# Rescheduling of the start-up phase and first main-loop trip of a two-layer graph-network kernel: batch 1 row staging, merged weight sums, batch 1 degrees, batch 2 front end

A Trainium2 kernel in Tile, reviewed for correctness before it was run.

## The reference

~~~python
import numpy as np
import jax
import jax.numpy as jnp
def _softmax(x, axis=-1):
    return jax.nn.softmax(x, axis=axis)
def _gelu(x):
    return jax.nn.gelu(x, approximate=True)
def _silu(x):
    return jax.nn.silu(x)
def _sigmoid(x):
    return jax.nn.sigmoid(x)
def _layernorm(x, axis=-1, eps=1e-5):
    m = jnp.mean(x, axis=axis, keepdims=True)
    v = jnp.var(x, axis=axis, keepdims=True)
    return (x - m) / jnp.sqrt(v + eps)
def _scatter_add(tgt, idx, src, axis=0):
    return tgt.at[idx].add(src)
def _segment_sum(src, seg, n):
    return jax.ops.segment_sum(src, seg, n)
kernel_name = 'mk_adj_preln_d2_adj_512_aa432c'
def setup_inputs(seed: int = 0):
    np.random.seed(seed)
    _w = jnp.asarray
    def _rec_inputs():
        import jax
        import jax.numpy as jnp
        _gk = jax.random.key(seed)
        x = -0.0003929 + 0.9999 * jax.random.normal(jax.random.fold_in(_gk, 1), (32, 512, 512), jnp.float32)
        _w = (1.0 + jnp.arange(512, dtype=jnp.float32)) ** -0.5
        _w = _w / _w.mean()
        _pij = jnp.clip(0.03125 * _w[:, None] * _w[None, :], 0.0, 1.0)
        _a = jax.random.uniform(jax.random.fold_in(_gk, 2), (32, 512, 512)) < _pij
        _a = jnp.logical_or(_a, jnp.eye(512, dtype=bool))
        _af = _a.astype(jnp.float32)
        _af = _af * jax.random.uniform(jax.random.fold_in(_gk, 3), (32, 512, 512), jnp.float32, 0.05, 1)
        adj = _af
        _nm = jnp.ones((32, 512), dtype=bool)
        nodemask = jnp.where(_nm, 1.0, 0.0).astype(jnp.float32)
        return x, adj, nodemask
    x, adj, nodemask = _rec_inputs()
    def _L0_gnn_setup():
        import jax, jax.numpy as jnp
        import numpy as np
        EPS = 1e-06
        key = jax.random.key(seed)
        k1, k2, k3 = jax.random.split(key, 3)
        B, N, F, O = (8, 4096, 512, 512)
        x = jax.random.normal(k1, (B, N, F), dtype=jnp.float32)
        adj = jax.random.uniform(k2, (B, N, N), dtype=jnp.float32)
        W = jax.random.normal(k3, (O, 2 * F), dtype=jnp.float32) * (1.0 / np.sqrt(2 * F))
        return {'x': x, 'adj': adj, 'W': W}
    _L0_gnn_all = _L0_gnn_setup()
    _L0_gnn_in = {k: v for k, v in _L0_gnn_all.items() if k in ('W', )}
    del _L0_gnn_all
    def _L1_gnn_setup():
        import jax, jax.numpy as jnp
        import numpy as np
        B, N, IN_DIM, ATT_DIM = (2, 8192, 512, 512)
        key = jax.random.key(seed)
        k1, k2, k3, k4 = jax.random.split(key, 4)
        X = jax.random.normal(k1, (B, N, IN_DIM), dtype=jnp.float32)
        adj = jax.random.uniform(k2, (B, N, N), dtype=jnp.float32)
        mask = jnp.ones((B, N), dtype=jnp.float32)
        Wqk = jax.random.normal(k3, (IN_DIM, 2 * ATT_DIM), dtype=jnp.float32) / np.sqrt(IN_DIM)
        Wv = jax.random.normal(k4, (IN_DIM, IN_DIM), dtype=jnp.float32) / np.sqrt(IN_DIM)
        return {'X': X, 'adj': adj, 'mask': mask, 'Wqk': Wqk, 'Wv': Wv}
    _L1_gnn_all = _L1_gnn_setup()
    _L1_gnn_in = {k: v for k, v in _L1_gnn_all.items() if k in ('Wqk', 'Wv', )}
    del _L1_gnn_all
    return {
        "x": x,
        "adj": adj,
        "nodemask": nodemask,
        "L0_gnn_W": _L0_gnn_in["W"],
        "L1_gnn_Wqk": _L1_gnn_in["Wqk"],
        "L1_gnn_Wv": _L1_gnn_in["Wv"],
    }
def reference(x, adj, nodemask, L0_gnn_W, L1_gnn_Wqk, L1_gnn_Wv):
    import jax
    import jax.numpy as jnp
    def _L0_gnn_ref(x, adj, W):
        import jax, jax.numpy as jnp
        import numpy as np
        EPS = 1e-06
        deg = jnp.sum(adj, axis=-1, keepdims=True)
        agg = jnp.einsum('bij,bjf->bif', adj, x) / jnp.maximum(deg, EPS)
        cat = jnp.concatenate([x, agg], axis=2)
        out = jnp.einsum('bnf,of->bno', cat, W)
        return jax.nn.relu(out)
    def _L1_gnn_ref(X, adj, mask, Wqk, Wv):
        import jax, jax.numpy as jnp
        import numpy as np
        B, N, IN_DIM, ATT_DIM = (2, 8192, 512, 512)
        qk = X @ Wqk
        q, k = jnp.split(qk, 2, axis=-1)
        v = X @ Wv
        att_dim = q.shape[-1]
        inv_scale = 1.0 / jnp.sqrt(jnp.float32(att_dim))
        k_m = k * mask[:, :, None]
        agg = jnp.einsum('bij,bjd->bid', adj, k_m)
        w = inv_scale * mask * jnp.einsum('bid,bid->bi', q, agg)
        L = jax.nn.softmax(w, axis=1)[:, :, None] * v
        return L
    h = jnp.maximum(_layernorm(x, axis=-1), 0.0)
    x = x + _L0_gnn_ref(h, adj, L0_gnn_W)
    h = jnp.maximum(_layernorm(x, axis=-1), 0.0)
    x = x + _L1_gnn_ref(h, adj, nodemask, L1_gnn_Wqk, L1_gnn_Wv)
    return x
~~~

## The kernel before

This version passed the check below.

Parts that the change does not touch are left out, as marked.

~~~python
import math
from contextlib import ExitStack
import concourse.bass as bass
import concourse.tile as tile
from concourse import mybir
from concourse.bass import ts
from concourse.masks import make_identity
from concourse._compat import with_exitstack
from concourse.bass_isa import ReduceOp
F32 = mybir.dt.float32
AF = mybir.ActivationFunctionType
ALU = mybir.AluOpType
AX = mybir.AxisListType
P = 128
DEG_EPS = 1e-6
LN_EPS = 1e-5
@with_exitstack
def kernel_body(
    ctx: ExitStack,
    tc: tile.TileContext,
    x: bass.AP,
    adj: bass.AP,
# ... lines 23 to 27 left out
):
    nc = tc.nc
    B, N, F = x.shape
    C = N // P
    H = F // 2
    Q = 4
    R = 32
    assert N == F == 512 and w0.shape[0] == F and wv.shape[1] == F and B > 3
    scale = 1.0 / math.sqrt(wqk.shape[1] // 2)
    const = ctx.enter_context(tc.tile_pool(name="const", bufs=1))
    big = ctx.enter_context(tc.tile_pool(name="big", bufs=1))
    small = ctx.enter_context(tc.tile_pool(name="small", bufs=2))
    dram = ctx.enter_context(tc.tile_pool(name="dram", bufs=2, space=bass.MemoryType.DRAM))
    ps_m = ctx.enter_context(tc.tile_pool(name="ps_m", bufs=6, space=bass.MemoryType.PSUM))
    ps_r = ctx.enter_context(tc.tile_pool(name="ps_r", bufs=2, space=bass.MemoryType.PSUM))
    LEFT = {1: 0, 2: 1, 3: 2, 4: 3, 5: 4, 6: 5, 7: 6}
    RIGHT = {1: 0, 2: 2, 3: 3, 4: 1, 5: 4, 6: 5, 7: 6}
    LEFT_IN = {1: 0, 2: 2, 3: 1, 4: 3, 5: 4, 6: 5, 7: 6}
    PLACE = {2: 0, 3: 1, 4: 2, 7: 3, 1: 4, 6: 5, 5: 6}
    AT = {p: j for j, p in PLACE.items()}
    ORDER = [1, 2, 6, 5, 7, 3, 4]
    def slots(tag, bufs, name, pool=None):
        return (pool or big).tile([P, 7, 2, H], F32, tag=tag, bufs=bufs, name=name)
    def block(name):
        return big.tile([P, 2, H], F32, tag="tmp", bufs=4, name=name)
    def mm_tile(name):
        return ps_m.tile([P, 2, H], F32, tag="m", name=name)
    def seed_tile(name):
        return ps_r.tile([P, 2, H], F32, tag="r", name=name)
# ... lines 57 to 74 left out
    def block_product(k, p, lt, rt, first):
        right = rt(k)
        for rc in range(2):
            for dk in range(2):
# ... lines 79 to 85 left out
                )
    def product(name, terms, place, finish, seed=False, sooner=False):
        def m(k, p, first):
            for n, (lt, rt) in enumerate(terms):
# ... lines 90 to 153 left out
    def half_tile(name):
        return big.tile([P, 2, 512], F32, tag="n", bufs=2, name=name)
# ... lines 156 to 159 left out
    def exchange(src, name, t=None, queues=one_queue):
        if t is None:
            t = big.tile([P, 8, P], F32, tag="s", bufs=2, name=name)
# ... lines 163 to 167 left out
    mhalf = const.tile([P, C], F32, name="mhalf")
    nc.vector.memset(mhalf, -0.5)
    X, AT_, DEG, W, Y, H1M, H1T, U, TV, HT = ({} for _ in range(10))
    def xu_tile(name):
        return big.tile([P, C * 512], F32, tag="xu", bufs=2, name=name)
    def room_x(b):
        t = xu_tile(f"xu_{b}")
        X[b] = t.rearrange("p (c f) -> p c f", c=C)
        U[b] = t.rearrange("p (k i f) -> p k i f", k=4, i=2)
    def load_x(b):
        room_x(b)
        load_rows(X[b], x[b])
    def norm_tiles(name):
        k = name[0]
        mv = small.tile([P, C, 2], F32, tag=f"mv{k}", name=f"mv{name}")
        rstd = small.tile([P, C], F32, tag=f"rstd{k}", name=f"rstd{name}")
        nmr = small.tile([P, C], F32, tag=f"nmr{k}", name=f"nmr{name}")
        return mv, rstd, nmr
    def statistics(src, t, c, name):
        st = small.tile([P, 6], F32, tag="st", bufs=4, name=f"st{name}_{c}")
        nc.vector.bn_stats(st, src)
        nc.vector.bn_aggr(t[0][:, c, :], st)
    def variance(t, a=0, b=C):
        mv, rstd, nmr = t
        nc.vector.tensor_scalar(rstd[:, a:b], mv[:, a:b, 1], LN_EPS, None, op0=ALU.add)
        nc.gpsimd.tensor_tensor(rstd[:, a:b], rstd[:, a:b], mhalf[:, a:b], op=ALU.pow)
    def shift(t, a=0, b=C):
        mv, rstd, nmr = t
        nc.vector.scalar_tensor_tensor(
# ... lines 197 to 200 left out
    def scratch(tag, name):
        return dram.tile([C, P, 512], F32, tag=tag, name=name)
    def halves(d):
        return d.rearrange("(h c) (q r) j -> h (c q) r j", h=2, q=Q)
    class Turned:
        def __init__(self, tag, b):
            self.d = scratch(f"d{tag}", f"d{tag}_{b}")
            self.tag, self.b = tag, b
            self.s = {}
        def read(self, h):
            self.s[h] = exchange(halves(self.d)[h], f"s{self.tag}_{self.b}_{h}")
        def turn(self, h, dst):
            o = dst[:, 2 * h:2 * h + 2, :, :].rearrange("p a b (k r) -> p k (a b) r", r=R)
            nc.vector.transpose(o, self.s.pop(h).rearrange("p k (c r) -> p k c r", r=R))
# ... lines 215 to 217 left out
    class FrontH:
        def __init__(self, b):
# ... lines 220 to 222 left out
            self.n = {}
        def load(self, h, t=None):
            self.n[h] = half_tile(f"n_{self.b}_{h}") if t is None else t
            half_rows(self.n[h], x[self.b], h)
        def stats(self, c):
            statistics(self.n[c // 2][:, c % 2, :], self.t, c, f"0_{self.b}")
        def write(self, c):
            v = self.n[c // 2][:, c % 2, :]
            normalize(v, v, self.t, c)
            nc.sync.dma_start(out=self.to.d[c], in_=v)
        def turn(self, h):
            self.to.turn(h, HT.get(self.b, hT))
        def sums(self, i):
            left_sums(of(HT.get(self.b, hT)))[i]()
    class FrontA:
        def __init__(self, b):
            self.b = b
            self.to = Turned("aT", b)
            DEG[b] = small.tile([P, C], F32, tag="deg", bufs=4, name=f"deg_{b}")
            self.rdeg = small.tile([P, C], F32, tag="rdeg", name=f"rdeg_{b}")
            self.n = {}
        def load(self, h):
            self.n[h] = half_tile(f"a_{self.b}_{h}")
            half_rows(self.n[h], adj[self.b], h)
        def sum(self, c):
            v = self.n[c // 2][:, c % 2, :]
            nc.scalar.activation(v, v, AF.Copy, accum_out=DEG[self.b][:, c:c + 1])
        def degrees(self, h):
            v = DEG[self.b][:, 2 * h:2 * h + 2]
            nc.vector.tensor_scalar(v, v, DEG_EPS, None, op0=ALU.max)
            nc.vector.reciprocal(self.rdeg[:, 2 * h:2 * h + 2], v)
        def factor(self):
            W[self.b] = small.tile([P, C], F32, tag="wd", bufs=3, name=f"wd_{self.b}")
            nc.gpsimd.tensor_tensor(W[self.b], DEG[self.b], mraw[:, :, self.b], op=ALU.mult)
        def write(self, c):
            v = self.n[c // 2][:, c % 2, :]
            nc.scalar.activation(v, v, AF.Copy, scale=self.rdeg[:, c:c + 1])
            nc.sync.dma_start(out=self.to.d[c], in_=v)
        def turn(self, h):
            if h == 0 and self.b not in AT_:
                AT_[self.b] = slots("aT", 1, f"aT_{self.b}")
            self.to.turn(h, AT_[self.b])
        def sums(self, i):
            left_sums(of(AT_[self.b]))[i]()
    class FrontH1:
        def __init__(self, b):
# ... lines 269 to 271 left out
            self.x1 = dram.tile([P, 2048], F32, tag="dx1", name=f"dx1_{b}")
            self.raw = {}
        def stats(self, c):
            statistics(X[self.b][:, c, :], self.t, c, f"1_{self.b}")
        def keep(self):
            nc.sync.dma_start(out=self.x1, in_=X[self.b].rearrange("p c f -> p (c f)"))
        def rows(self, c):
            return H1M[self.b][:, 2 * (c // 2):2 * (c // 2) + 2, c % 2, :]
        def write(self, c, t=None):
            if c == 0:
                H1M[self.b] = slots("yh", 1, f"h1m_{self.b}")
            self.raw[c] = self.rows(c) if t is None else t
            normalize(self.raw[c], X[self.b][:, c, :].rearrange("p (a f) -> p a f", a=2), self.t, c)
            nc.sync.dma_start(out=self.to.d[c].rearrange("p (a f) -> p a f", a=2), in_=self.raw[c])
        def mask(self, c):
            nc.scalar.activation(self.rows(c), self.raw[c], AF.Copy, scale=mraw[:, c, self.b:self.b + 1])
        def masked_sums(self, i):
            right_sums(of(H1M[self.b]))[i]()
        def turn(self, h):
            if h == 0:
                H1T[self.b] = big.tile([P, 7, 7, P], F32, tag="h1T", bufs=1, name=f"h1T_{self.b}")
            for a in range(2):
                self.to.turn_slot(h, a, H1T[self.b][:, 2 * h + a, 0:4, :].rearrange("p i f -> p (i f)"))
        def sums(self, i):
            left_sums(lambda s: H1T[self.b][:, s, 0:4, :])[i]()
        def inner_sums(self, i):
            swap = {0: 0, 1: 2, 2: 1, 3: 3, 4: 4, 5: 5, 6: 6}
            left_sums(lambda n: H1T[self.b][:, :, swap[n], :])[i]()
    class Stream:
        def __init__(self):
            self.d = dram.tile([7, P, 2, H], F32, tag="dw1", bufs=1, name="dw1")
            self.tiles = []
            self.n = 0
        def load(self):
            k = ORDER[self.n % 7]
            t = big.tile([P, 2, H], F32, tag="w1", bufs=4, name=f"w1_{self.n}")
# ... lines 308 to 325 left out
    def layer0_out(b, w1):
        def place(r, c):
            return block(f"o_{b}_{r}{c}")
        def finish(r, c, o, p, s):
# ... lines 330 to 333 left out
            nc.vector.scalar_tensor_tensor(dst, p, 0.0, dst, op0=ALU.max, op1=ALU.add)
        return product(f"o_{b}", [(HT.get(b, hT), w1), (AT_[b], right(Y[b]))], place, finish)
    def layer1_u(b):
        return product(f"u_{b}", [(AT_[b], right(H1M[b]))], *into(U[b]), seed=b + 1 == B)
    def layer1_tv(b):
        t = TV[b] = tv
        left = H1T[b]
        def m(k, banks, first):
            for half in ((2, 1), (3, 0)):
                for n in half:
                    if first:
                        banks[n] = (seed_tile if n < 2 and k != 1 else mm_tile)(f"ptv_{b}_{k}_{n}")
                    for i, p in enumerate(range(2 * n, min(2 * n + 2, 7))):
                        j = AT[p]
# ... lines 348 to 356 left out
        def part(o, n):
            first = [0, 4, 8, 10][n] + (2 if n < 2 else 3) * (o % 2)
            return t[:, o // 2, :, first:first + min(2, 7 - 2 * n), :].rearrange("p w b f -> p w (b f)")
        def parts(k, banks, first, use):
            for half in m(k, banks, first):
                yield
                for n in half:
                    use(n, banks[n][:, :, 0:P * min(2, 7 - 2 * n)])
        def keep(o):
            return lambda n, p: copy(part(o, n), p)
        def plus(o):
            return lambda n, p: add(part(o, n), p, part(o, n))
        pp, pr, pq, m5 = {}, {}, {}, {}
        def keep5(n, p):
            m5[n] = block(f"m5_tv_{b}_{n}")[:, :, 0:P * min(2, 7 - 2 * n)]
            copy(m5[n], p)
        yield from parts(1, pp, True, keep(0))
        yield from parts(2, pr, True, plus(0))
        yield from parts(6, pp, False, keep(1))
        yield from parts(5, pq, True, keep5)
        yield from parts(7, pp, False, lambda n, p: add(part(3, n), p, m5[n]))
        yield from parts(3, pq, False, plus(1))
        yield from parts(4, pp, False, keep(2))
    def layer1_one(b, which):
        t = TV[b] = tv
# ... lines 382 to 406 left out
        def parts(k, banks, first, use):
            for n in m(k, banks, first):
                yield
                use(n, like(n, banks[n]))
        def keep(o):
            return lambda n, p: copy(part(o, n), p)
        def plus(o):
            return lambda n, p: add(part(o, n), p, part(o, n))
        pp, pr, pq, m5 = {}, {}, {}, {}
        def keep5(n, p):
            m5[n] = like(n, block(f"m5_w_{which}_{b}_{n}").rearrange("p a f -> p (a f)"))
            copy(m5[n], p)
        yield from parts(1, pp, True, keep(0))
        yield from parts(2, pr, True, plus(0))
        yield from parts(6, pp, False, keep(1))
        yield from parts(5, pq, True, keep5)
        yield from parts(7, pp, False, lambda n, p: add(part(3, n), p, m5[n]))
        yield from parts(3, pq, False, plus(1))
        yield from parts(4, pp, False, keep(2))
    def whole(b, which):
        lt = H1T[b][:, :, 0:4, :].rearrange("p s (d r) f -> p s d (r f)", d=2)
# ... lines 428 to 430 left out
    def layer1_t(b):
# ... lines 432 to 434 left out
        def finish(r, c, o, p, s):
            p = p.rearrange("p a (i f) -> p a i f", i=2)
            if s is None:
                copy(rows(r, c), p)
            else:
                add(rows(r, c), p, s.rearrange("p a (i f) -> p a i f", i=2))
        return product(f"t_{b}", [whole(b, 0)], lambda r, c: rows(r, c).rearrange("p a i f -> p a (i f)"), finish, seed=True)
    def layer1_v(b, post):
        lt, rt = whole(b, 1)
# ... lines 444 to 475 left out
    class Post:
        def __init__(self, b, f1):
            self.b, self.f1 = b, f1
            self.acc = small.tile([P, C], F32, tag="acc", name=f"acc_{b}")
            self.w = small.tile([P, C], F32, tag="w", name=f"w_{b}")
            self.e = small.tile([P, C], F32, tag="e", name=f"e_{b}")
            self.sm = small.tile([P, C], F32, tag="sm", name=f"sm_{b}")
            for n in ("top", "gtop", "ntop", "es", "gs", "rs"):
                setattr(self, n, small.tile([P, 1], F32, tag=n, name=f"{n}_{b}"))
            self.n = {}
        def recombine(self, i, rows, which, on=None):
            def s(j):
                p = PLACE[j]
                first, step = (4 + p, 3) if p >= 4 else (4 * (p // 2) + p % 2, 2)
                t = TV[self.b][:, :, which, first:first + step + 1:step, :]
                return t if rows is None else t[:, rows]
            o, x1, x2 = [(2, 1, 2), (1, 1, 6), (5, 1, 5), (3, 5, 3), (6, 1, 7), (7, 5, 7), (4, 6, 4)][i]
            add(s(o), s(x1), s(x2), on)
# ... lines 494 to 504 left out
        def maximum(self):
            nc.gpsimd.partition_all_reduce(self.gtop, self.top, channels=P, reduce_op=ReduceOp.max)
        def shift(self):
            nc.vector.tensor_scalar(self.ntop, self.gtop, -1.0, None, op0=ALU.mult)
        def exponents(self):
            nc.scalar.activation(self.e, self.w, AF.Exp, bias=self.ntop)
        def row_sum(self):
            nc.vector.tensor_reduce(self.es, self.e, AX.X, ALU.add)
            nc.gpsimd.partition_all_reduce(self.gs, self.es, channels=P, reduce_op=ReduceOp.add)
        def weights(self):
            nc.vector.reciprocal(self.rs, self.gs)
            nc.vector.tensor_scalar(self.sm, self.e, self.rs, None, op0=ALU.mult)
# ... lines 517 to 521 left out
        def add_x1(self, h):
            nc.gpsimd.dma_start(out=self.half(h), in_=self.f1.x1[:, ts(h, 1024)], accum_op=ALU.add)
        def load_x1(self):
            self.o = xu_tile(f"out_{self.b}").rearrange("p (c f) -> p c f", c=C)
            nc.sync.dma_start(out=self.o.rearrange("p c f -> p (c f)"), in_=self.f1.x1)
        def plus(self, r, c, v):
            for a in range(2):
# ... lines 529 to 532 left out
        def store_block(self, r, c):
            for q, dst in enumerate(by_rows(out[self.b])):
                (nc.scalar if q % 2 else nc.sync).dma_start(
                    out=dst[:, 2 * r:2 * r + 2, ts(c, H)], in_=self.o[q * R:(q + 1) * R, 2 * r:2 * r + 2, ts(c, H)]
                )
# ... lines 538 to 541 left out
    wide = const.tile([P, 14, 2, H], F32, name="wide")
    w2R, hT = wide[:, 0:7], wide[:, 7:14]
    tv = const.tile([P, 2, 2, 14, P], F32, name="tv")
# ... lines 545 to 561 left out
    mraw = const.tile([P, C, B], F32, name="mraw")
# ... lines 563 to 571 left out
    def keep_chunk(dst, c, name, by=copy):
        by(
            dst[:, 2 * (c // 2):2 * (c // 2) + 2, :, ts(c % 2, P)],
            held.pop((name, c)).rearrange("p (a b i) -> p a b i", a=2, b=2),
        )
    FH, FA, F1 = {}, {}, {}
    stream = Stream()
    mv_shape = [P, 7, 7, 2, P]
    def mv_tile(name):
        return big.tile(mv_shape, F32, tag="mv", bufs=1, name=name)
    def start():
        late = big.tile([P, 7, 7, P], F32, tag="h1T", bufs=1, name="late").rearrange("p s i f -> p (s i f)")
        identity = held["identity"] = late[:, 5120:5248]
        make_identity(nc, identity)
        still = late[:, 5248:5248 + 512]
        nc.vector.memset(still, 0.0)
        mv = mv_tile("mv")
        room = mv.rearrange("p s i a f -> p (s i a f)")
        spread = tv.rearrange("p r w n f -> p (r w n f)")
        HT[1] = spread[:, 3584:7168].rearrange("p (s b f) -> p s b f", s=7, b=2)
        w1R = spread[:, 0:3584].rearrange("p (s b f) -> p s b f", s=7, b=2)
        def rows16(n):
            return room[:, n:n + 2048].rearrange("p (k f) -> p k f", f=P)
        sq, sk, s1 = rows16(0), rows16(2048), rows16(7168)
        wk_rows = weight_source(wqk[:, F:2 * F])
        wq_rows = wqk[:, 0:F].rearrange("(q c r) j -> c q r j", q=Q, c=C)
        exchange(wk_rows[0:8], "swk_0", sk[:, 0:8], two_queues)
        for d in range(C):
            exchange(wq_rows[d], f"swq_{d}", sq[:, 4 * d:4 * d + 4], two_queues)
        exchange(wk_rows[8:16], "swk_1", sk[:, 8:16], two_queues)
        room_x(0)
        for h in range(2):
            half_rows(X[0][:, 2 * h:2 * h + 2, :], x[0], h, two_queues)
        s2 = []
        for h in range(2):
            s2.append(exchange(weight_source(w0[:, F:2 * F])[8 * h:8 * h + 8], f"sw2_{h}", None, two_queues))
        fa = FA[0] = FrontA(0)
        fa.load(0)
        fa.load(1)
        exchange(weight_source(w0[:, 0:F]), "sw1", s1)
        fh = FH[1] = FrontH(1)
        for h in range(2):
            fh.load(h, room[:, 9216 + 1024 * h:9216 + 1024 * (h + 1)].rearrange("p (c f) -> p c f", c=2))
        wqT = late[:, 0:2048].rearrange("p (c f) -> p c f", c=C)
        wkT = late[:, 2048:4096].rearrange("p (c f) -> p c f", c=C)
        mask_sb, mask_by = late[:B, 4096:4608], late[:B, 4608:5120]
        nc.sync.dma_start(out=mask_sb, in_=nodemask)
        wvN = xu_tile("wvN").rearrange("p (c f) -> p c f", c=C)
        load_rows(wvN, wv)
        spare = mm_tile("spare").rearrange("p a f -> p (a f)")
        for n in range(5):
            nc.tensor.matmul(spare, still[:, 0:P], still, start=True, stop=True)
        t = norm_tiles("0_0")
        h0 = hT
        def chunk(c):
            return block(f"h_{c}").rearrange("p a f -> p (a f)")
        v = {}
        def normal(c):
            v[c] = chunk(c)
            nc.scalar.activation(
                in_order(v[c]), natural(X[0][:, c, :]), AF.Relu, scale=t[1][:, c:c + 1], bias=t[2][:, c:c + 1]
            )
        def multiply(d, h):
            if h == 0:
                held["m", d] = mm_tile(f"pm_{d}")
            for a in range(C):
                nc.tensor.matmul(
                    held["m", d][:, h, :], wqT[:, a, ts(d, P)], wkT[:, a, ts(h, H)],
                    start=(a == 0), stop=(a == C - 1), skip_group_check=True,
                )
        def place(d, which, src):
            nc.scalar.activation(
                mv[:, 2 * (d // 2):2 * (d // 2) + 2, 2 * (d % 2):2 * (d % 2) + 2, which, :],
                src.rearrange("p (a b f) -> p a b f", a=2, b=2), AF.Copy, scale=1.0 if which else scale,
            )
        def place_m(d):
            place(d, 0, held["m", d].rearrange("p a f -> p (a f)"))
        turn_natural(sk[:, 0:8], 0, wkT)
        for d in range(C):
            turn_ordered(sq[:, 4 * d:4 * d + 4], d, wqT)
        turn_natural(sk[:, 8:16], 1, wkT)
        for h in range(2):
            for c in (2 * h, 2 * h + 1):
                statistics(X[0][:, c, :], t, c, "0_0")
            variance(t, 2 * h, 2 * h + 2)
            shift(t, 2 * h, 2 * h + 2)
        for h in range(2):
            for k in range(2):
# ... lines 660 to 682 left out
        def scale_a(c):
            rows[c] = block(f"a_{c}").rearrange("p a f -> p (a f)")
            nc.scalar.activation(
                in_order(rows[c]), natural(fa.n[c // 2][:, c % 2, :]), AF.Copy, scale=fa.rdeg[:, c:c + 1]
            )
        p = Plan()
        p.at(0, r2[0])
        for c in range(2, 4):
            p.at(0, turn_chunk, Later(v, c), c, "h")
            p.at(0, keep_chunk, h0, c, "h", copy if c == 2 else nc.vector.tensor_copy)
        p.at(0, l0[0])
        p.at(0, r2[2])
        p.at(0, l0[2])
        for f in (r2[1], l0[1], r2[3], l0[3]):
            p.at(1, f)
        p.at(1, fa.sum, 0)
        p.at(1, fa.sum, 1)
        p.at(2, fa.degrees, 0)
        p.at(2, fa.sum, 2)
        p.at(2, fa.sum, 3)
        p.at(3, fa.degrees, 1)
        r1 = right_sums(of(w1R))
        for h in range(2):
            for k in range(2):
                p.at(4 + h, turn_right, s1[:, 8 * h:8 * h + 8], h, k, w1R)
                p.at(6, r1[2 * h + k])
        p.at(4, scale_a, 0)
        p.at(4, scale_a, 1)
        p.at(4, scale_a, 2)
        p.at(4, turn_chunk, Later(rows, 0), 0, "a")
        p.at(5, keep_chunk, a0, 0, "a")
        p.at(5, turn_chunk, Later(rows, 1), 1, "a")
        p.at(5, scale_a, 3)
        p.at(6, keep_chunk, a0, 1, "a")
        p.at(6, turn_chunk, Later(rows, 2), 2, "a")
        run(layer0_y(0), 7, p)
        for f in right_sums(of(Y[0])):
            f()
        def outer(s):
            return mv[:, s, 0:4, :, :].rearrange("p i a f -> p (i a f)")
        def inner(s):
            return mv[:, :, s, :, :].rearrange("p s a f -> p s (a f)")
        weights = [right_sums(outer)[k] for k in range(4)] + [right_sums(inner)[k] for k in range(4)]
        def mask_order():
            nc.vector.tensor_copy(in_order(mask_by), natural(mask_sb))
        def mask_turn():
            m = held["pmk"] = mm_tile("pmk").rearrange("p a f -> p (a f)")[:, 0:C * B].rearrange("p (c b) -> p c b", c=C)
            for c in range(C):
                nc.tensor.transpose(m[:, c, :], mask_by[:, ts(c, P)], identity[:B, :B])
        def mask_keep():
            copy(mraw, held["pmk"])
        fb = FA[1] = FrontA(1)
        p = Plan()
        p.at(0, keep_chunk, a0, 2, "a")
        p.at(0, turn_chunk, Later(rows, 3), 3, "a")
        p.at(1, keep_chunk, a0, 3, "a")
        p.at(1, fb.load, 0)
        p.at(1, fb.load, 1)
        la = left_sums(of(a0))
        def keep_w1(slot):
            nc.sync.dma_start(out=stream.d[slot], in_=w1R[:, slot])
        for slot in (0, 1, 3):
            p.at(2, keep_w1, slot)
        p.at(2, la[0])
        p.at(2, la[2])
        for c in range(C):
            p.at(2, fh.stats, c)
            p.at(5, fh.write, c)
        p.at(2, variance, fh.t)
        p.at(3, la[1])
        p.at(3, la[3])
        p[5].insert(0, lambda: shift(fh.t))
        p.at(5, mask_order)
        p.at(5, fh.to.read, 0)
        p.at(5, fh.to.read, 1)
        for slot in (2, 4, 5, 6):
            p.at(6, keep_w1, slot)
        p.at(7, mask_turn)
        p.at(8, mask_keep)
        for c in range(C):
            p.at(6 + c, fb.sum, c)
            p.at(8 + c, lambda c=c: place(c, 1, wvN[:, c, :]))
            p.at(9 + c, fb.write, c)
        for h in range(2):
            p.at(8 + h, fb.degrees, h)
        p.at(10, fh.turn, 0)
        p.at(11, fh.turn, 1)
        for k in range(4):
            p.at(11 + (k + 1) // 2, fh.sums, k)
        f = F1[0] = FrontH1(0)
        p.at(12, f.stats, 0)
        p.at(12, f.stats, 1)
        p.at(13, variance, f.t, 0, 2)
        p.at(13, weights[0])
        run(layer0_out(0, right(w1R)), 14, p)
        def write(c):
            f.write(c, block(f"h1_{f.b}_{c}"))
        Y[1] = w1R
        p = Plan()
        p.at(0, f.stats, 2)
        p.at(0, shift, f.t, 0, 2)
        p.at(0, write, 0)
        p.at(0, f.stats, 3)
        p.at(0, variance, f.t, 2, 4)
        p.at(1, write, 1)
        p.at(1, shift, f.t, 2, 4)
        p.at(1, f.keep)
        p.at(1, f.mask, 0)
        p.at(1, f.mask, 1)
        p.at(2, write, 2)
        p.at(2, write, 3)
        p.at(2, weights[1])
        p.at(3, f.mask, 2)
        p.at(3, f.mask, 3)
        fh = FH[2] = FrontH(2)
        for k in range(4):
            p.at(4, f.masked_sums, k)
        p.at(3, f.to.read, 0)
        p.at(4, f.to.read, 1)
        p.at(5, weights[2])
        p.at(6, weights[3])
        for n in range(4):
            p.at(6, stream.load)
        run(layer0_y(1), 7, p)
        p = Plan()
        p.at(0, f.turn, 0)
        p.at(0, fb.to.read, 0)
        p.at(1, f.turn, 1)
        p.at(1, fb.to.read, 1)
        p.at(1, fh.load, 0)
        p.at(2, fh.load, 1)
        p.at(3, load_x, 1)
        p.at(2, FA[0].factor)
        p.at(2, weights[4])
        r1 = right_sums(of(Y[1]))
        p.at(5, r1[0])
        p.at(6, r1[2])
        p.at(3, fb.turn, 0)
        for c in range(C):
            p.at(4 + c // 2, fh.stats, c)
        p.at(6, variance, fh.t)
        run(layer1_u(0), 7, p)
        return weights[5:], mv
    engines = {
        mybir.EngineType.PE, mybir.EngineType.Activation, mybir.EngineType.DVE, mybir.EngineType.SP,
        mybir.EngineType.Pool,
    }
    with tc.manual_schedule(engines=engines):
        weights, mvR = start()
        post = None
        for i in range(1, B):
            more, last = i + 1 < B, i + 1 == B
            f = F1[i] = FrontH1(i)
            p = Plan()
            for n in range(3):
                p.at(2 * n + 1, stream.load)
            right_y = right_sums(of(Y[i]))
            if i == 1:
                p.at(0, FA[1].turn, 1)
                for k in (0, 2):
                    p.at(0, FA[1].sums, k)
                th = FH[2]
                p.at(0, shift, th.t)
                for c in range(C):
                    p.at(1 + c, th.write, c)
            else:
                p.at(0, right_y[0])
                p.at(0, right_y[2])
            for k in (1, 3):
                p.at(2 + 2 * (k // 2), FA[i].sums, k)
                p.at(2 + 2 * (k // 2), right_y[k])
            if i == 1:
                fa = FA[2] = FrontA(2)
                p.at(4, fa.load, 0)
                p.at(5, th.to.read, 0)
                p.at(6, fa.load, 1)
                for h in range(2):
                    for c in range(2):
                        p.at(7 + 2 * h + c, fa.sum, 2 * h + c)
                        p.at(9 + 2 * h + c, fa.write, 2 * h + c)
                    p.at(8 + 2 * h, fa.degrees, h)
                for k, g in enumerate(weights):
                    p.at([6, 7, 8][k], g)
                FH[3] = FrontH(3)
                p.at(12, FH[3].load, 0)
                p.at(13, FH[3].load, 1)
            f1 = F1[i - 1]
            for k in range(4):
                p.at(k // 2, f1.sums, k)
            if post is not None:
                for c in range(C):
                    p.at(2 + c, post.apply, c)
                p.at(3, post.add_x1, 0)
                p.at(5, post.add_x1, 1)
                p.at(9, post.store, 0)
                p.at(11, post.store, 1)
            for k in range(4):
                p.at(2 + k, f1.inner_sums, k)
            if 1 < i and i + 2 < B:
                fh = FH[i + 2]
                late = i == 2
                if late:
                    p.at(3, fh.load, 0)
                    p.at(5, fh.load, 1)
                for c in range(C):
                    p.at((6 if late else 3) + c, fh.stats, c)
                    p.at([11, 12, 13, 13][c] if late else 10 + c, fh.write, c)
                p.at(9 if late else 7, variance, fh.t)
                p.at(10 if late else 9, shift, fh.t)
            if more:
                th = FH[i + 1]
                p.at([6, 7, 6][i] if i < 3 else 4, th.to.read, 1)
                p.at(11, th.turn, 0)
            if 1 < i and i + 2 < B:
                fa = FA[i + 2] = FrontA(i + 2)
                p.at(12, fa.load, 0)
            p.at(12, f.stats, 0)
            p.at(12, f.stats, 1)
            p.at(13, variance, f.t, 0, 2)
            run(layer0_out(i, stream.take), 14, p)
            post = Post(i - 1, F1[i - 1])
            p = Plan()
            p.at(0, f.stats, 2)
            p.at(0, shift, f.t, 0, 2)
            p.at(0, f.stats, 3)
            p.at(1, variance, f.t, 2, 4)
            if last:
                p.at(1, FA[i].factor)
            p.at(3, shift, f.t, 2, 4)
            for c in range(C):
                p.at([2, 3, 5, 6][c], f.write, c)
                p.at(8 + c, f.mask, c)
            p.at(1, f.keep)
            for k in range(4):
                p.at([10, 12, 12, 12][k], f.masked_sums, k)
            if 1 < i and i + 2 < B:
                p.at(1, fa.load, 1)
                for h in range(2):
                    for c in range(2):
                        p.at(4 + 4 * h + 2 * c, fa.sum, 2 * h + c)
                    p.at(8 + 4 * h, fa.degrees, h)
            if i == 1:
                fa = FA[3] = FrontA(3)
                p.at(11, fa.load, 0)
                p.at(13, fa.load, 1)
                fh = FH[3]
                for c in range(C):
                    p.at(4 + c, fh.stats, c)
                    p.at(9 + c, fh.write, c)
                p.at(7, variance, fh.t)
                p[9].insert(0, lambda t=fh.t: shift(t))
            if more:
                p.at(3, th.turn, 1)
                for k in range(4):
                    p.at(5 + k // 2, th.sums, k)
            p.at(8, f.to.read, 0)
            p.at(9, f.to.read, 1)
            if not last:
                for k in range(7):
                    p.at(12 + k // 4, post.recombine, k, 0, 0)
                run(layer1_tv(i - 1), 14, p)
            else:
                t_plan, v_plan = Plan(), Plan()
                for n, fs in p.items():
                    (t_plan if n < 7 else v_plan)[2 * n % 14] = fs
                for k in range(7):
                    v_plan.at(1 + 2 * (k // 4), post.recombine, k, None, 0)
# ... lines 950 to 956 left out
            if more:
                p.at(0, f.turn, 0)
                p.at(1, f.turn, 1)
                p.at(2, FA[i + 1].to.read, 0)
                p.at(3, FA[i + 1].to.read, 1)
                for n in range(4):
                    p.at(0, stream.load)
            if more:
                for k in range(7):
# ... lines 966 to 970 left out
                if i == 1:
                    for c in range(C):
                        p.at(3 + c, fa.sum, c)
                    p.at(5, fa.degrees, 0)
                elif i + 2 < B:
                    for c in range(C):
                        p.at(c, fa.write, c)
                if 1 < i and i + 3 < B:
                    FH[i + 3] = FrontH(i + 3)
                    p.at(6, FH[i + 3].load, 0)
            else:
                p.at(0, f.turn, 0)
                p.at(1, post.shift)
                p.at(1, post.exponents)
                p.at(1, post.row_sum)
                p.at(1, f.turn, 1)
                p.at(2, post.weights)
                for k in range(4):
                    p.at(2 + k // 2, f.sums, k)
                p.at(3, lambda: add(mvR[:, :, 1], mvR[:, :, 4], mvR[:, :, 0]))
                for k in range(4):
                    p.at(5 + k // 2, post.recombine, k, None, 1)
            run(layer1_u(i), 7, p)
            if more:
                p = Plan()
                fb = FA[i + 1]
                p.at(2, fb.turn, 0)
                p.at(3, fb.turn, 1)
                p.at(4, fb.sums, 0)
                p.at(4, fb.sums, 2)
                p.at(1, load_x, i + 1)
                p.at(0, post.shift)
                p.at(1, post.exponents)
                p.at(2, post.row_sum)
                p.at(4, post.weights)
                for k in range(7):
                    p.at(3 + k // 2, post.recombine, k, None, 1)
                p.at(2, FA[i].factor)
                if i == 1:
                    p.at(0, fa.degrees, 1)
                    for c in range(C):
                        p.at(2 + c, fa.write, c)
                    FH[4] = FrontH(4)
                elif i + 3 < B:
                    p.at(0, FH[i + 3].load, 1)
                if i + 2 < B:
                    p.at(5, FH[i + 2].to.read, 0)
                run(layer0_y(i + 1), 7, p)
        final = Post(B - 1, F1[B - 1])
# ... lines 1020 to 1036 left out
        p.at(2, post.store, 1)
        p.at(1, final.shift)
        p.at(1, final.exponents)
        p.at(1, final.row_sum)
        p.at(2, final.weights)
        run(layer1_v(B - 1, final), 7, p)
_INS = ['x', 'adj', 'nodemask', 'L0_gnn_W', 'L1_gnn_Wqk', 'L1_gnn_Wv']
_OUTS = [((32, 512, 512), 'float32')]
def kernel(**inputs):
# ... lines 1046 to 1052 left out
    for name in _INS:
        a = _np.ascontiguousarray(inputs[name])
        arrays[f"in_{name}_dram"] = a
        args.append(nc.dram_tensor(f"in_{name}_dram", a.shape, _mybir.dt.from_np(a.dtype), kind="ExternalInput").ap())
    for i, (shape, dtype) in enumerate(_OUTS):
        dt = _mybir.dt.from_np(_np.dtype(dtype))
        args.append(nc.dram_tensor(f"out_{i}_dram", shape, dt, kind="ExternalOutput").ap())
# ... lines 1060 to 1065 left out
~~~

## The change

The change moves start-up work earlier so that less of it falls in the first main-loop trip. The rows of x for batch 1 are staged in the `late` scratch instead of the `mv` scratch, `wvN` is placed in `mv` at step 2 of the first `layer0_out`, and the weight sums start at step 5. The degree work for batch 1 is pulled forward. The shift and the writes of `FH[2]` and the left sums of batch 0's second layer (`f.sums`) now run inside `start()`.

~~~diff
--- before.py
+++ after.py
@@ -610,9 +610,9 @@
         fa.load(1)
         exchange(weight_source(w0[:, 0:F]), "sw1", s1)
         fh = FH[1] = FrontH(1)
         for h in range(2):
-            fh.load(h, room[:, 9216 + 1024 * h:9216 + 1024 * (h + 1)].rearrange("p (c f) -> p c f", c=2))
+            fh.load(h, late[:, 1024 * h:1024 * (h + 1)].rearrange("p (c f) -> p c f", c=2))
         wqT = late[:, 0:2048].rearrange("p (c f) -> p c f", c=C)
         wkT = late[:, 2048:4096].rearrange("p (c f) -> p c f", c=C)
         mask_sb, mask_by = late[:B, 4096:4608], late[:B, 4608:5120]
         nc.sync.dma_start(out=mask_sb, in_=nodemask)
@@ -746,84 +746,90 @@
         p.at(2, la[0])
         p.at(2, la[2])
         for c in range(C):
             p.at(2, fh.stats, c)
-            p.at(5, fh.write, c)
+            p.at(2, lambda c=c: place(c, 1, wvN[:, c, :]))
         p.at(2, variance, fh.t)
         p.at(3, la[1])
         p.at(3, la[3])
-        p[5].insert(0, lambda: shift(fh.t))
+        p.at(3, shift, fh.t)
+        for c in range(C):
+            p.at(5 + c // 2, fh.write, c)
         p.at(5, mask_order)
-        p.at(5, fh.to.read, 0)
-        p.at(5, fh.to.read, 1)
+        for k in range(3):
+            p.at(5, weights[k])
+        p.at(6, fh.to.read, 0)
+        p.at(6, fh.to.read, 1)
         for slot in (2, 4, 5, 6):
             p.at(6, keep_w1, slot)
         p.at(7, mask_turn)
         p.at(8, mask_keep)
-        for c in range(C):
-            p.at(6 + c, fb.sum, c)
-            p.at(8 + c, lambda c=c: place(c, 1, wvN[:, c, :]))
-            p.at(9 + c, fb.write, c)
+        p.at(6, weights[3])
         for h in range(2):
-            p.at(8 + h, fb.degrees, h)
+            for c in (2 * h, 2 * h + 1):
+                p.at(6 + c, fb.sum, c)
+                p.at(9 + c, fb.write, c)
+            p.at(7 + h, fb.degrees, h)
+            p.at(7 + h, weights[4 + h])
         p.at(10, fh.turn, 0)
         p.at(11, fh.turn, 1)
-        for k in range(4):
-            p.at(11 + (k + 1) // 2, fh.sums, k)
+        p.at(11, fh.sums, 0)
+        p.at(13, fh.sums, 2)
+        p.at(13, fh.sums, 1)
+        fd = FH[2] = FrontH(2)
+        for h in range(2):
+            p.at(13, fd.load, h)
         f = F1[0] = FrontH1(0)
         p.at(12, f.stats, 0)
         p.at(12, f.stats, 1)
-        p.at(13, variance, f.t, 0, 2)
-        p.at(13, weights[0])
+        p.at(12, variance, f.t, 0, 2)
         run(layer0_out(0, right(w1R)), 14, p)
         def write(c):
             f.write(c, block(f"h1_{f.b}_{c}"))
         Y[1] = w1R
         p = Plan()
         p.at(0, f.stats, 2)
+        p.at(0, f.stats, 3)
         p.at(0, shift, f.t, 0, 2)
-        p.at(0, write, 0)
-        p.at(0, f.stats, 3)
         p.at(0, variance, f.t, 2, 4)
+        p.at(0, fh.sums, 3)
+        p.at(1, write, 0)
         p.at(1, write, 1)
+        p.at(1, f.keep)
         p.at(1, shift, f.t, 2, 4)
-        p.at(1, f.keep)
-        p.at(1, f.mask, 0)
-        p.at(1, f.mask, 1)
-        p.at(2, write, 2)
-        p.at(2, write, 3)
-        p.at(2, weights[1])
-        p.at(3, f.mask, 2)
-        p.at(3, f.mask, 3)
-        fh = FH[2] = FrontH(2)
+        p.at(3, write, 2)
+        p.at(3, write, 3)
+        for c in range(C):
+            p.at(3 + c // 2, f.mask, c)
+        p.at(4, f.to.read, 0)
+        p.at(4, f.to.read, 1)
         for k in range(4):
-            p.at(4, f.masked_sums, k)
-        p.at(3, f.to.read, 0)
-        p.at(4, f.to.read, 1)
-        p.at(5, weights[2])
-        p.at(6, weights[3])
+            p.at(5, f.masked_sums, k)
+        p.at(6, weights[6])
         for n in range(4):
             p.at(6, stream.load)
         run(layer0_y(1), 7, p)
         p = Plan()
         p.at(0, f.turn, 0)
         p.at(0, fb.to.read, 0)
         p.at(1, f.turn, 1)
         p.at(1, fb.to.read, 1)
-        p.at(1, fh.load, 0)
-        p.at(2, fh.load, 1)
-        p.at(3, load_x, 1)
-        p.at(2, FA[0].factor)
-        p.at(2, weights[4])
+        p.at(1, load_x, 1)
+        p.at(1, FA[0].factor)
+        for c in range(C):
+            p.at(2 + c // 2, fd.stats, c)
+        p.at(3, variance, fd.t)
         r1 = right_sums(of(Y[1]))
-        p.at(5, r1[0])
-        p.at(6, r1[2])
-        p.at(3, fb.turn, 0)
+        p.at(4, fb.turn, 0)
+        p.at(4, r1[0])
+        p.at(4, shift, fd.t)
+        p.at(4, r1[2])
         for c in range(C):
-            p.at(4 + c // 2, fh.stats, c)
-        p.at(6, variance, fh.t)
+            p.at(5, fd.write, c)
+        for k in range(4):
+            p.at(5 + k // 2, f.sums, k)
         run(layer1_u(0), 7, p)
-        return weights[5:], mv
+        return weights[7:], mv
     engines = {
         mybir.EngineType.PE, mybir.EngineType.Activation, mybir.EngineType.DVE, mybir.EngineType.SP,
         mybir.EngineType.Pool,
     }
@@ -840,36 +846,33 @@
             if i == 1:
                 p.at(0, FA[1].turn, 1)
                 for k in (0, 2):
                     p.at(0, FA[1].sums, k)
-                th = FH[2]
-                p.at(0, shift, th.t)
-                for c in range(C):
-                    p.at(1 + c, th.write, c)
             else:
                 p.at(0, right_y[0])
                 p.at(0, right_y[2])
             for k in (1, 3):
                 p.at(2 + 2 * (k // 2), FA[i].sums, k)
                 p.at(2 + 2 * (k // 2), right_y[k])
             if i == 1:
                 fa = FA[2] = FrontA(2)
-                p.at(4, fa.load, 0)
-                p.at(5, th.to.read, 0)
-                p.at(6, fa.load, 1)
+                p.at(1, fa.load, 0)
+                p.at(3, FH[2].to.read, 0)
+                p.at(3, fa.load, 1)
                 for h in range(2):
                     for c in range(2):
                         p.at(7 + 2 * h + c, fa.sum, 2 * h + c)
                         p.at(9 + 2 * h + c, fa.write, 2 * h + c)
                     p.at(8 + 2 * h, fa.degrees, h)
                 for k, g in enumerate(weights):
-                    p.at([6, 7, 8][k], g)
+                    p.at(6 + k, g)
                 FH[3] = FrontH(3)
                 p.at(12, FH[3].load, 0)
                 p.at(13, FH[3].load, 1)
             f1 = F1[i - 1]
-            for k in range(4):
-                p.at(k // 2, f1.sums, k)
+            if i > 1:
+                for k in range(4):
+                    p.at(k // 2, f1.sums, k)
             if post is not None:
                 for c in range(C):
                     p.at(2 + c, post.apply, c)
                 p.at(3, post.add_x1, 0)
@@ -890,9 +893,9 @@
                 p.at(9 if late else 7, variance, fh.t)
                 p.at(10 if late else 9, shift, fh.t)
             if more:
                 th = FH[i + 1]
-                p.at([6, 7, 6][i] if i < 3 else 4, th.to.read, 1)
+                p.at(6 if i == 2 else 4, th.to.read, 1)
                 p.at(11, th.turn, 0)
             if 1 < i and i + 2 < B:
                 fa = FA[i + 2] = FrontA(i + 2)
                 p.at(12, fa.load, 0)
~~~

## The check

The check is the build for the chip, then a run in the instruction-level simulator with its race detector on. The run must end, and the outputs must be finite and agree with the reference within bounds. The ways it can end:

A. it passes
B. a data race: two accesses to the same memory (SBUF, PSUM or DRAM) that nothing orders, a PSUM bank conflict among them
C. a semaphore race: a wait that different increments can meet, or an increment or clear that is not ordered with a wait and can change what the wait sees
D. deadlock or hang: instructions wait on each other for ever, whether the build finds the cycle, the simulator stops, or the run times out
E. NaN or inf turns up in an output or on the way
F. wrong values: finite, but they differ from the reference by more than the check allows
G. a read of memory that was never written or still holds another tile's data, or an access out of bounds
H. the build refuses the kernel: no space, an operand or instruction that the hardware rules do not allow, or a check of the builder such as low-precision accumulation
I. the chip stops the program with an error

## The review, before the run

**Batch 1 degrees (least trust).** `FrontA.sum(c)` writes column c of `DEG[b]` through `accum_out`. `degrees(h)` reads columns 2h and 2h+1, clamps them in place and writes the reciprocal to `rdeg`. Tile orders accesses by trace order, so the plan step decides which comes first.
- The new loop has `p.at(6 + c, fb.sum, c)`, so sums 0, 1, 2, 3 fall at steps 6, 7, 8, 9.
- `p.at(7 + h, fb.degrees, h)` puts degrees(0) at 7 and degrees(1) at 8.
- degrees(0) is appended after sum 1 in step 7, so it is correct.
- degrees(1) at step 8 follows sum 2 but precedes sum 3 at step 9. It reads `DEG[1][:, 3]` before anything has written it.
- The old code had `8 + h`, with the sums appended first, so degrees(1) followed sum 3 in step 9.

The `deg` tag has `bufs=4` and `DEG[1]` is its second tile, so no earlier tile used that slot. The bytes were never written and hold the simulator's NaN fill. If the clamp keeps NaN, it and `reciprocal` carry NaN into `rdeg[:, 3]`. Sum 3 later repairs `DEG`, but not `rdeg`. `fb.write(3)` at step 12 scales 128 adjacency rows by it. These go through DRAM into `AT_[1]` and the batch 1 aggregates. If the clamp instead drops NaN, `rdeg` becomes 1e6 and the rows are finite but wrong.

**x[1] in `late`.** `fh.load` now targets `late[:, 0:2048]`, which is exactly `wqT = late[:, 0:2048]`. The call stays where it was, ahead of the four `turn_ordered(sq..., d, wqT)` calls.
- Both are accesses to one tile, so the DMA is ordered before the `wqT` writes and there is no race.
- `wqT` therefore overwrites the rows.
- `fh.stats` and `fh.write` then normalise transposed Wq instead of x[1].
- Those values have variance near 1/512, so this result is finite. `HT[1]` is unrelated to x[1], which puts errors of order 0.5 into batch 1.

This alone fails the comparison, but only at the end of the run.

**Checked and found safe.**
- `mv` scratch: `s1` occupies 7168:9216 and is read in `layer0_y(0)`. The `wvN` placement at step 2 of `layer0_out(0)` comes later.
- Weight sums: 0–2 at step 5, 3 at step 6, 4 and 5 at steps 7 and 8, 6 in `layer0_y(1)`, and `weights[7:]` leaves one. Order is kept and all placements precede them.
- `n` slots (2): `fb.write` ends at step 12 and `fd.load` is at 13. `fd.write` is in `layer1_u(0)` step 5, before `FA[2].load`.
- `s` slots (2): `fh` is read at 6 and turned at 10 and 11. F1[0] is read in `layer0_y(1)` and turned at steps 0 and 1 of `layer1_u(0)`, ahead of each `fb` read. `fb` is turned before the `FH[2]` reads at 3 and 4.
- `tmp` slots (4): four `h1` blocks coexist in step 3 of `layer0_y(1)`. Masks 0 and 1 in the same step release two, and masks 2 and 3 follow at 4. No slot cycle is visible.
- FH[2]: stats at 2 and 3, variance after the last stats, shift at 4, writes at 5, DRAM read in the next phase.
- `fh.sums` in order 0, 2, 1, 3 matches the order used for `la`. Sum 3 lands before its product.
- `f.sums` moved into `layer1_u(0)`, and the `if i > 1` guard stops it running twice.
- PSUM use and semaphores are unchanged in kind, and Tile generates the waits.

**Which failure shows first.** The step 8 read injects NaN long before outputs are compared. The simulator fills never-written memory rather than refusing it, so the likeliest report is a non-finite value. A report of the unwritten read itself is the main alternative.

A 1%, B 2%, C 1%, D 3%, E 54%, F 15%, G 22%, H 1%, I 1%

Forecast: E

## The result

The version deadlocked.

~~~text
DeadlockException: Deadlock detected!
Tile h1_0_3_617 (needed by I-618, InstActivation from kernel.py::200) is waiting for a slot of tag 'tmp' of pool 'big' (bufs=4); all of that tag's slots are held by h1_0_0_593, h1_0_1_597, h1_0_2_614, m5_y_1_608.
If the tiles on a line above must be live at the same time, raise bufs= for their tag or give some of them another tag.
  line 1063, in kernel: with _tile.TileContext(nc) as tc:
~~~

## The repair

A later version passed the same check. Against the failing version:

~~~diff
--- before.py
+++ after.py
@@ -604,26 +604,21 @@
             half_rows(X[0][:, 2 * h:2 * h + 2, :], x[0], h, two_queues)
         s2 = []
         for h in range(2):
             s2.append(exchange(weight_source(w0[:, F:2 * F])[8 * h:8 * h + 8], f"sw2_{h}", None, two_queues))
         fa = FA[0] = FrontA(0)
         fa.load(0)
         fa.load(1)
         exchange(weight_source(w0[:, 0:F]), "sw1", s1)
         fh = FH[1] = FrontH(1)
-        for h in range(2):
-            fh.load(h, late[:, 1024 * h:1024 * (h + 1)].rearrange("p (c f) -> p c f", c=2))
         wqT = late[:, 0:2048].rearrange("p (c f) -> p c f", c=C)
         wkT = late[:, 2048:4096].rearrange("p (c f) -> p c f", c=C)
         mask_sb, mask_by = late[:B, 4096:4608], late[:B, 4608:5120]
-        nc.sync.dma_start(out=mask_sb, in_=nodemask)
-        wvN = xu_tile("wvN").rearrange("p (c f) -> p c f", c=C)
-        load_rows(wvN, wv)
         spare = mm_tile("spare").rearrange("p a f -> p (a f)")
         for n in range(5):
             nc.tensor.matmul(spare, still[:, 0:P], still, start=True, stop=True)
         t = norm_tiles("0_0")
         h0 = hT
         def chunk(c):
             return block(f"h_{c}").rearrange("p a f -> p (a f)")
         v = {}
         def normal(c):
@@ -670,18 +665,23 @@
         for c in range(2):
             turn_chunk(v[c], c, "h")
         for c in range(2):
             keep_chunk(h0, c, "h")
         multiply(3, 1)
         for c in range(2, 4):
             normal(c)
         place_m(2)
         place_m(3)
+        for h in range(2):
+            fh.load(h, late[:, 1024 * h:1024 * (h + 1)].rearrange("p (c f) -> p c f", c=2))
+        nc.sync.dma_start(out=mask_sb, in_=nodemask)
+        wvN = xu_tile("wvN").rearrange("p (c f) -> p c f", c=C)
+        load_rows(wvN, wv)
         r2, l0 = right_sums(of(w2R)), left_sums(of(h0))
         a0 = AT_[0] = slots("aT", 1, "aT_0")
         AT_[1] = a0
         rows = {}
         def scale_a(c):
             rows[c] = block(f"a_{c}").rearrange("p a f -> p (a f)")
             nc.scalar.activation(
                 in_order(rows[c]), natural(fa.n[c // 2][:, c % 2, :]), AF.Copy, scale=fa.rdeg[:, c:c + 1]
             )
@@ -762,50 +762,52 @@
         for slot in (2, 4, 5, 6):
             p.at(6, keep_w1, slot)
         p.at(7, mask_turn)
         p.at(8, mask_keep)
         p.at(6, weights[3])
         for h in range(2):
             for c in (2 * h, 2 * h + 1):
                 p.at(6 + c, fb.sum, c)
                 p.at(9 + c, fb.write, c)
-            p.at(7 + h, fb.degrees, h)
-            p.at(7 + h, weights[4 + h])
+            p.at(7 + 2 * h, fb.degrees, h)
+            p.at(7 + 2 * h, weights[4 + h])
         p.at(10, fh.turn, 0)
         p.at(11, fh.turn, 1)
         p.at(11, fh.sums, 0)
         p.at(13, fh.sums, 2)
+        p.at(13, lambda: shift(F1[0].t, 0, 2))
         p.at(13, fh.sums, 1)
         fd = FH[2] = FrontH(2)
         for h in range(2):
             p.at(13, fd.load, h)
         f = F1[0] = FrontH1(0)
         p.at(12, f.stats, 0)
         p.at(12, f.stats, 1)
         p.at(12, variance, f.t, 0, 2)
         run(layer0_out(0, right(w1R)), 14, p)
         def write(c):
             f.write(c, block(f"h1_{f.b}_{c}"))
         Y[1] = w1R
         p = Plan()
         p.at(0, f.stats, 2)
         p.at(0, f.stats, 3)
-        p.at(0, shift, f.t, 0, 2)
         p.at(0, variance, f.t, 2, 4)
         p.at(0, fh.sums, 3)
         p.at(1, write, 0)
         p.at(1, write, 1)
         p.at(1, f.keep)
         p.at(1, shift, f.t, 2, 4)
+        for c in range(2):
+            p.at(2, f.mask, c)
         p.at(3, write, 2)
         p.at(3, write, 3)
-        for c in range(C):
-            p.at(3 + c // 2, f.mask, c)
+        for c in range(2, 4):
+            p.at(3, f.mask, c)
         p.at(4, f.to.read, 0)
         p.at(4, f.to.read, 1)
         for k in range(4):
             p.at(5, f.masked_sums, k)
         p.at(6, weights[6])
         for n in range(4):
             p.at(6, stream.load)
         run(layer0_y(1), 7, p)
         p = Plan()
@@ -854,25 +856,25 @@
                 p.at(2 + 2 * (k // 2), FA[i].sums, k)
                 p.at(2 + 2 * (k // 2), right_y[k])
             if i == 1:
                 fa = FA[2] = FrontA(2)
                 p.at(1, fa.load, 0)
                 p.at(3, FH[2].to.read, 0)
                 p.at(3, fa.load, 1)
                 for h in range(2):
                     for c in range(2):
-                        p.at(7 + 2 * h + c, fa.sum, 2 * h + c)
-                        p.at(9 + 2 * h + c, fa.write, 2 * h + c)
-                    p.at(8 + 2 * h, fa.degrees, h)
+                        p.at([9, 9, 10, 11][2 * h + c], fa.sum, 2 * h + c)
+                        p.at(12 + h, fa.write, 2 * h + c)
+                    p.at([10, 11][h], fa.degrees, h)
                 for k, g in enumerate(weights):
                     p.at(6 + k, g)
                 FH[3] = FrontH(3)
-                p.at(12, FH[3].load, 0)
+                p.at(13, FH[3].load, 0)
                 p.at(13, FH[3].load, 1)
             f1 = F1[i - 1]
             if i > 1:
                 for k in range(4):
                     p.at(k // 2, f1.sums, k)
             if post is not None:
                 for c in range(C):
                     p.at(2 + c, post.apply, c)
                 p.at(3, post.add_x1, 0)
~~~

## Which parts matter

Each of these was run through the same check:

- the repair without its part at lines 613 to 614 (from `for h in range(2):`) of the failing version: passed the check
- the repair without its part at lines 777 to 792 (from `p.at(13, fh.sums, 1)`) of the failing version: passed the check
- the repair without its part at lines 863 to 869 (from `p.at(7 + 2 * h + c, fa.sum, 2 * h + c)`) of the failing version: passed the check
- only the part of the repair at lines 799 to 802 (from `p.at(3, write, 2)`) of the failing version: read memory that it had not written, or went out of bounds ("RuntimeError: Attempt to read data for sbuf tensor deg_1_370 (id: 41) accessed memory that's partially uninitialized")
- the repair without its part at lines 771 to 772 (from `p.at(7 + h, fb.degrees, h)`) of the failing version: read memory that it had not written, or went out of bounds ("RuntimeError: Attempt to read data for sbuf tensor deg_1_370 (id: 41) accessed memory that's partially uninitialized")
- only the part of the repair at lines 618 to 679 (from `nc.sync.dma_start(out=mask_sb, in_=nodemask)`) of the failing version: deadlocked, as before

## Why

**The slots.** `block(name)` takes its tile from pool `big` with `tag="tmp", bufs=4`. In the plan run by `run(layer0_y(1), 7, p)`, each `write(c)` opens one block, `block(f"h1_{f.b}_{c}")`. That block is last read by `mask(c)`, an activation with `self.raw[c]` as its input, and by the store to DRAM.

The failing version puts `write` 0 and 1 at step 1 and `write` 2 and 3 at step 3. `p.at(3 + c // 2, f.mask, c)` then puts masks 0 and 1 at step 3, appended after both writes, and masks 2 and 3 at step 4. In code order no h1 block can be released before all four have been opened, so these blocks alone fill the tag.

The message names a fifth tile, `m5_y_1_608`. Its number falls between `h1_0_1_597` and `h1_0_2_614`. The lines of `product` that create it are left out. The visible siblings `layer1_tv` and `layer1_one` show the pattern: `keep5` takes a `block` for product 5 and product 7 adds it. Their `yield from` lines put 5 fourth and 7 fifth.

**Code order.** `h1_0_0`, `h1_0_1`, `m5_y_1` and `h1_0_2` are first written, and four of four slots are held. Next comes the waiter, I-618, the activation that first writes `h1_0_3`. After it, still in step 3, come masks 0 and 1. The slots of `h1_0_0` and `h1_0_1` can be freed only after masks 0 and 1, and those are later activations on the waiter's own engine, inside `tc.manual_schedule`. Five live tiles do not fit in four slots. The version before had masks 0 and 1 at step 1 and writes 2 and 3 at step 2.

**The cure.** The part at lines 799 to 802 puts masks 0 and 1 at step 2, ahead of writes 2 and 3, so two slots can be freed before `h1_0_2` and `h1_0_3` are opened. Applied alone, it removed the deadlock, and the run then stopped on `deg_1_370`. It shortens the lifetimes and so cures the cause.

**A second fault behind it.** `p.at(7 + h, fb.degrees, h)` puts `degrees(1)` at step 8, while `fb.sum` of chunk 3 is at step 9. The clamp therefore reads a column of `DEG[1]` that was never written. The repair's `7 + 2 * h` puts `degrees(1)` at step 9, after that sum. The repair without this part failed with "partially uninitialized", so this part is needed as well as the cure for the deadlock; the repair without the part at 799 to 802 is not run.

**Parts not needed for the check.** The repair still passed when any one of three parts was left out: 613–614, 777–792 (the moved `shift`) and 863–869 (the `FA[2]` and `FH[3]` timing). The part at 618–679 alone deadlocked as before, so by itself it does not cure the slot fault.

**Not settled.**
- Part 618–679 also loads `x[1]` into `late` after the last `multiply`. In the failing version that load precedes the `wqT` writes to the same columns, so by the code the rows would be overwritten. No run has the other two faults repaired and this one left in, so its effect is not run. Leaving out 613–614 passed because the later load remained.
- What kept `m5_y_1` from being released in time lies in left-out lines.
- Raising `bufs` for `tmp`, as the message suggests, is not run.

## On a chip

The deadlock is found while the kernel is built, so no program reaches a chip; if that order were forced and the waiter given the slot of `h1_0_0` or `h1_0_1`, the ScalarE queue, which the Trainium skill's PSUM page calls strict FIFO, would wait on a mask queued behind the waiter. The `DEG` read behind it would do harm: by the code, the reciprocal for chunk 3 of batch 1 would come from whatever bytes lay there (not run on a chip).

## The review in hindsight

The review reached the right buffer and stopped early: "four `h1` blocks coexist in step 3 of `layer0_y(1)`. Masks 0 and 1 in the same step release two, and masks 2 and 3 follow at 4. No slot cycle is visible." It counted only the h1 blocks as users of `tmp` during that stretch. Four live tiles in four slots leave no margin, so one more user in that span can close the cycle.

The `product` lines that open `m5_y_1` are left out, and missing its exact place is no fault. But `keep5` in `layer1_tv` and `layer1_one` shows that such a generator takes a `block` for product 5 and holds it until product 7, both in the middle of the run. The masks in step 3 are also appended after `write` 3, so they cannot help it. The diff shows the old masks 0 and 1 ahead of writes 2 and 3.

The review was right about `degrees(1)` reading before `fb.sum` of chunk 3; two runs confirm it as a second fault. Its class was wrong: "The simulator fills never-written memory rather than refusing it", whereas the run refused the read. "This alone fails the comparison", said of `wqT` and `x[1]`, remains not run.

## What to carry to other kernels

When a change moves the last reader of a pooled tile later, count every tile of that tag live at each step, including those opened by helper generators that run between the plan's items. If the count reaches `bufs`, check that each release comes before the next first write, above all when both sit on one engine. Do not stop at the first fault: here a build-time deadlock hid a statistic used one step before its last part was written, and the part that removed the deadlock left that second fault standing.
